# A change to a kernel

A Trainium2 kernel in Tile for eight cores. Each change is traced through the code before it is run; then its result is given, and at the end why.

## The inputs

From the reference program:

~~~python
kernel_name = 'mk_hybrid_d1_jaxref_r8_0e1078'
~~~

The reference program's inputs, by name, type and shape, before any split over the cores:

~~~text
L0_attn_a_x: bfloat16 [16, 256, 128]
L0_attn_a_Wqkv: bfloat16 [384, 128]
L0_attn_a_bqkv: bfloat16 [384]
L0_attn_a_Wproj: bfloat16 [128, 128]
L0_attn_a_bproj: bfloat16 [128]
L0_attn_a_qn_w: bfloat16 [8]
L0_attn_a_kn_w: bfloat16 [8]
L0_attn_b_Wq: bfloat16 [128, 128]
L0_attn_b_Wk: bfloat16 [128, 128]
L0_attn_b_Wv: bfloat16 [128, 128]
L0_attn_b_Wo: bfloat16 [128, 128]
L0_attn_b_lambda_q1: bfloat16 [8]
L0_attn_b_lambda_k1: bfloat16 [8]
L0_attn_b_lambda_q2: bfloat16 [8]
L0_attn_b_lambda_k2: bfloat16 [8]
L0_ffn_gate_w: bfloat16 [8, 128]
L0_ffn_w1: bfloat16 [8, 128, 128]
L0_ffn_w2: bfloat16 [8, 128, 128]
L0_ffn_w3: bfloat16 [8, 128, 128]
L0_ffn_w1s: bfloat16 [1, 128, 128]
L0_ffn_w2s: bfloat16 [1, 128, 128]
L0_ffn_w3s: bfloat16 [1, 128, 128]
~~~

## The kernel

This version passes the check below.

~~~python
import contextlib
import math
import numpy as np
import ml_dtypes
from concourse import mybir
import concourse.bass as bass
import heapq
F32 = mybir.dt.float32
BF16 = mybir.dt.bfloat16
AF = mybir.ActivationFunctionType
OP = mybir.AluOpType
AX = mybir.AxisListType
LAMBDA_INIT = 0.8 - 0.6 * math.exp(-0.3 * 1)
P = 128
def input_shard_spec():
    return {"L0_attn_a_x": (("core_a", "core_b", "hbm"), None, None)}
def _rope_tables():
    T, d = 256, 8
    inv_freq = 1.0 / 10000.0 ** (np.arange(0, d, 2, dtype=np.float64) / d)
    pos = np.arange(T, dtype=np.float64)
    freqs = np.repeat(pos[:, None] * inv_freq[None, :], 2, axis=-1)
    sv = (np.arange(0, d, 2, dtype=np.float64) + 0.4 * d) / (1.4 * d)
    power = (pos - T // 2) / 512.0
    scale = sv[None, :] ** power[:, None]
    scale = np.concatenate([scale, scale], axis=-1)
    sc = d ** -0.5
    cq, sq = np.cos(freqs) * scale * sc, np.sin(freqs) * scale * sc
    ck, sk = np.cos(freqs) / scale, np.sin(freqs) / scale
    tile = lambda a: np.tile(a.T, (16, 1))
    c = np.concatenate([tile(cq), tile(ck)], axis=1)
    s = np.concatenate([tile(sq), tile(sk)], axis=1)
    return np.concatenate([c, s], axis=1).astype(np.float32)
def bc_(ap, dim, n):
    sh = list(ap.shape)
    sh[dim] = n
    return ap.broadcast_to(sh)
def kernel(tc, ins, outs):
    nc = tc.nc
    out = outs[0]
    ident_d = nc.inline_tensor(np.eye(P).astype(ml_dtypes.bfloat16), name="ident_c")
    rope_d = nc.inline_tensor(_rope_tables(), name="rope_c")
    m16 = np.repeat((np.arange(P)[:, None] // 8 == np.arange(16)[None, :]).astype(np.float32), P, axis=1)
    mask_d = nc.inline_tensor(m16.astype(ml_dtypes.bfloat16), name="mask_c")
    with contextlib.ExitStack() as stack, tc.sbuf_pool(name="const", bufs=1) as cp, \
         tc.sbuf_pool(name="pexp", bufs=8) as pp, \
         tc.psum_pool(name="psc", bufs=3) as psc, \
         tc.psum_pool(name="ph", bufs=3) as ph, \
         tc.psum_pool(name="pac", bufs=1) as pac:
        every = [cp.tile([P, 8, P], BF16, name=f"every{i}") for i in range(4)]
        mine = [cp.tile([P, P], BF16, name=f"mine{i}") for i in range(4)]
        cc = stack.enter_context(tc.collective(replica_groups=[list(range(8))], shared_outs=[e[:] for e in every], sems=4))
        xb = cp.tile([P, 4, P], BF16, name="xb")
        ident = cp.tile([P, P], BF16, name="ident")
        mask = cp.tile([P, 16, P], BF16, name="mask")
        wqkv_r = cp.tile([P, 3, P], BF16, name="wqkv_r")
        wsq_r = cp.tile([P, 5, P], BF16, name="wsq_r")
        gate_r = cp.tile([8, P], BF16, name="gate_r")
        w1 = cp.tile([P, 9, P], BF16, name="w1")
        w3 = cp.tile([P, 9, P], BF16, name="w3")
        w2 = cp.tile([P, 9, P], BF16, name="w2")
        brow = cp.tile([1, 384], BF16, name="brow")
        bpb = cp.tile([P, P], BF16, name="bpb")
        nw = cp.tile([P, 2], BF16, name="nw")
        lam4 = cp.tile([P, 4, 8], BF16, name="lam4")
        rope = cp.tile([P, 2, 512], F32, name="rope")
        nc.scalar.preload_act_table_set("natural_log_exp_and_others")
        x = ins["L0_attn_a_x"]
        nc.sync.dma_start(out=xb[:, 0:2], in_=x[0].rearrange("(t p) d -> p t d", p=P))
        nc.sync.dma_start(out=ident[:], in_=ident_d[:, :])
        nc.scalar.dma_start(out=wqkv_r[:], in_=ins["L0_attn_a_Wqkv"].rearrange("(g p) d -> p g d", p=P))
        nc.sync.dma_start(out=brow[:], in_=ins["L0_attn_a_bqkv"][:].unsqueeze(0))
        for i, k in enumerate(("qn_w", "kn_w")):
            nc.scalar.dma_start(out=nw[:, i:i + 1], in_=ins["L0_attn_a_" + k][:].partition_broadcast(16).unsqueeze(2))
        nc.sync.dma_start(out=mask[:], in_=mask_d.rearrange("p (h q) -> p h q", h=16))
        nc.sync.dma_start(out=xb[:, 2:4], in_=x[1].rearrange("(t p) d -> p t d", p=P))
        nc.sync.dma_start(out=wsq_r[:, 0], in_=ins["L0_attn_a_Wproj"][:, :])
        nc.sync.dma_start(out=gate_r[:], in_=ins["L0_ffn_gate_w"][:, :])
        nc.gpsimd.dma_start(out=bpb[:], in_=ins["L0_attn_a_bproj"][:].partition_broadcast(P))
        nc.sync.dma_start(out=w1[:, 8:9], in_=ins["L0_ffn_w1s"].rearrange("e i o -> i e o"))
        nc.sync.dma_start(out=w3[:, 8:9], in_=ins["L0_ffn_w3s"].rearrange("e i o -> i e o"))
        nc.sync.dma_start(out=w1[:, 0:8], in_=ins["L0_ffn_w1"].rearrange("e i o -> i e o"))
        nc.sync.dma_start(out=w3[:, 0:8], in_=ins["L0_ffn_w3"].rearrange("e i o -> i e o"))
        nc.sync.dma_start(out=w2[:, 8:9], in_=ins["L0_ffn_w2s"].rearrange("e i o -> i e o"))
        nc.sync.dma_start(out=w2[:, 0:8], in_=ins["L0_ffn_w2"].rearrange("e i o -> i e o"))
        for i, k in enumerate(("Wq", "Wk", "Wv", "Wo")):
            nc.sync.dma_start(out=wsq_r[:, 1 + i], in_=ins["L0_attn_b_" + k][:, :])
        for i, k in enumerate(("q1", "k1", "q2", "k2")):
            nc.gpsimd.dma_start(out=lam4[:, i], in_=ins["L0_attn_b_lambda_" + k][:].partition_broadcast(P))
        nc.sync.dma_start(out=rope[:], in_=rope_d.rearrange("p (a b) -> p a b", a=2))
        eps5 = cp.tile([P, 1], F32, name="eps5")
        eps6 = cp.tile([P, 1], F32, name="eps6")
        nc.vector.memset(eps5[:], 1e-5)
        nc.vector.memset(eps6[:], 1e-6)
        ones_r = cp.tile([1, P], BF16, name="ones_r")
        nc.vector.memset(ones_r[:], 1.0)
        mhalf = cp.tile([P, 8], F32, name="mhalf")
        nc.vector.memset(mhalf[:], -0.5)
        va = [cp.tile([P, 2, 16, 9], BF16, name=f"va{b}") for b in range(2)]
        vb = [cp.tile([P, 2, 16, 17], BF16, name=f"vb{b}") for b in range(2)]
        for b in range(2):
            nc.vector.memset(va[b][:], 1.0)
        for b in range(2):
            nc.gpsimd.memset(vb[b][:], 1.0)
        wqkvT = cp.tile([P, 384], BF16, name="wqkvT")
        wpT = cp.tile([P, 136], BF16, name="wpT")
        wbT = cp.tile([P, 4, P], BF16, name="wbT")
        wrT = cp.tile([P, 2, P], BF16, name="wrT")
        gwq = cp.tile([P, 1], F32, name="gwq")
        lam = cp.tile([P, 1], F32, name="lam")
        xbp = cp.tile([P, 4, P], F32, name="xbp")
        U = [(b, t) for b in range(2) for t in range(2)]
        mmb = pac.tile([P, 4, P], F32, name="mmb")
        mmf = lambda u: mmb[:, u]
        mmh = lambda u: mmb[:, u].bitcast(BF16)[:, 0:P]
        x1 = [cp.tile([P, P], F32, name=f"x1_{u}") for u in range(4)]
        x2 = [cp.tile([P, P], F32, name=f"x2_{u}") for u in range(4)]
        x3 = [cp.tile([P, P], F32, name=f"x3_{u}") for u in range(4)]
        def T(u, shape, dt, name):
            return cp.tile(shape, dt, name=name, tag=f"{name}_{u}")
        def transpose_block(srcs, dst):
            n = len(srcs)
            ps = ph.tile([P, 512], BF16, name="ps_w", tag="h")
            for i, s in enumerate(srcs):
                nc.tensor.transpose(ps[:, i * P:i * P + s.shape[0]], s, ident[0:s.shape[0], 0:s.shape[0]])
            w = (n - 1) * P + srcs[-1].shape[0]
            nc.vector.tensor_copy(dst, ps[:, 0:w])
        marks = {}
        def late():
            with tc.issue_after(marks["s0"].ins):
                transpose_block([wsq_r[:, 0], gate_r[:, :]], wpT[:])
            nc.gpsimd.tensor_tensor(out=xbp[:], in0=xb[:], in1=bc_(bpb[:].unsqueeze(1), 1, 4), op=OP.add)
            yield lambda: "s1" in marks
            with tc.issue_after(marks["s1"].ins):
                transpose_block([wsq_r[:, 1 + i] for i in range(4)], wbT[:].rearrange("p a b -> p (a b)"))
            nc.gpsimd.tensor_scalar(out=wbT[:, 3], in0=wbT[:, 3], scalar1=1.0 - LAMBDA_INIT, scalar2=0.0, op0=OP.mult, op1=OP.add)
            src = wbT[:, 0:2].rearrange("p a (c t) -> p a c t", t=2)
            dst = wrT[:].rearrange("p a (c t) -> p a c t", t=2)
            nc.gpsimd.tensor_scalar(out=dst[:, :, :, 0], in0=src[:, :, :, 1], scalar1=-1.0, scalar2=0.0, op0=OP.mult, op1=OP.add)
            nc.gpsimd.tensor_copy(dst[:, :, :, 1], src[:, :, :, 0])
            yield 1.0
            lp = cp.tile([P, 2, 8], F32, name="lp")
            l4 = lam4[:].rearrange("p (a c) d -> p a c d", c=2)
            nc.gpsimd.tensor_tensor(out=lp[:], in0=l4[:, :, 0], in1=l4[:, :, 1], op=OP.mult)
            ls = cp.tile([P, 2], F32, name="ls")
            l4b = cp.tile([P, 2, 4], F32, name="l4b")
            l2b = cp.tile([P, 2, 2], F32, name="l2b")
            nc.gpsimd.tensor_tensor(out=l4b[:], in0=lp[:, :, 0:4], in1=lp[:, :, 4:8], op=OP.add)
            nc.gpsimd.tensor_tensor(out=l2b[:], in0=l4b[:, :, 0:2], in1=l4b[:, :, 2:4], op=OP.add)
            nc.gpsimd.tensor_tensor(out=ls[:], in0=l2b[:, :, 0], in1=l2b[:, :, 1], op=OP.add)
            yield 0.5
            le = cp.tile([P, 2], F32, name="le")
            nc.scalar.activation(le[:], ls[:], AF.Exp)
            yield 0.5
            nc.gpsimd.tensor_tensor(out=lam[:], in0=le[:, 1:2], in1=le[:, 0:1], op=OP.subtract)
            nc.gpsimd.tensor_scalar(out=lam[:], in0=lam[:], scalar1=-LAMBDA_INIT, scalar2=None, op0=OP.add)
        def ln_T(u, src, dstT):
            st = T(u, [P, 6], F32, "st")
            mv = T(u, [P, 2], F32, "mv")
            nc.vector.bn_stats(st[:], src)
            nc.vector.bn_aggr(mv[:], st[:])
            ve = T(u, [P, 1], F32, "ve")
            rs = T(u, [P, 1], F32, "rs")
            nc.vector.tensor_scalar(out=ve[:], in0=mv[:, 1:2], scalar1=1e-5, scalar2=None, op0=OP.add)
            yield 0.9
            nc.gpsimd.tensor_tensor(out=rs[:], in0=ve[:], in1=mhalf[:, 0:1], op=OP.pow)
            yield 0.8
            xn = T(u, [P, P], BF16, "xn")
            nc.vector.tensor_scalar(out=xn[:], in0=src, scalar1=mv[:, 0:1], scalar2=rs[:, 0:1], op0=OP.subtract, op1=OP.mult)
            yield 0.4
            nc.tensor.transpose(mmh(u), xn[:], ident[:])
            yield 0.4
            nc.vector.tensor_copy(dstT, mmh(u))
            yield 0.4
        def proj(u, at, w, resid, dst):
            nc.tensor.transpose(mmh(u), at, ident[:])
            yield 0.4
            aT = T(u, [P, P], BF16, "aT")
            nc.vector.tensor_copy(aT[:], mmh(u))
            yield 0.4
            nc.tensor.matmul(mmf(u), lhsT=aT[:], rhs=w, start=True, stop=True)
            yield 0.4
            nc.vector.tensor_tensor(out=dst, in0=mmf(u), in1=resid, op=OP.add)
            yield 0.4
        def unit(u, qT, kT, v, width, post):
            qM = T(u, [P, 16, P], BF16, "qM")
            if u == 0 and width == 9:
                for j in range(4):
                    nc.vector.tensor_tensor(out=qM[:, 4 * j:4 * j + 4], in0=bc_(qT.unsqueeze(1), 1, 4), in1=mask[:, 4 * j:4 * j + 4], op=OP.mult)
            else:
                nc.vector.tensor_tensor(out=qM[:], in0=bc_(qT.unsqueeze(1), 1, 16), in1=mask[:], op=OP.mult)
            yield 0.1
            pv = pac.tile([P, 16, width], F32, name="pv", tag="pv")
            Es = {}
            def score(c):
                S = psc.tile([P, 4, P], F32, name="S", tag="S")
                hq, kt = c // 2, c % 2
                mi = nc.tensor.matmul(S[:].rearrange("p a b -> p (a b)"), lhsT=kT[:, kt * P:(kt + 1) * P], rhs=qM[:, 4 * hq:4 * hq + 4].rearrange("p a b -> p (a b)"), start=True, stop=True)
                if width == 9 and c == 7:
                    marks[f's{u}'] = mi
                return S
            def pvs(hq):
                for i in range(4):
                    h = 4 * hq + i
                    for kt in range(2):
                        nc.tensor.matmul(pv[:, h], lhsT=Es[2 * hq + kt][:, i], rhs=v[:, kt, h], start=kt == 0, stop=kt == 1)
            Ss = {c: score(c) for c in range(2)}
            for c in range(8):
                if c + 2 < 8:
                    Ss[c + 2] = score(c + 2)
                E = pp.tile([P, 4, P], BF16, name="E", tag="E")
                nc.scalar.activation(E[:], Ss.pop(c)[:], AF.Exp)
                Es[c] = E
                if c >= 2 and c % 2 == 0:
                    pvs(c // 2 - 1)
                if c == 7:
                    pvs(3)
                yield 0.58
            if width == 9 and u == 0:
                add(late(), 0.0)
            add(post(u, pv), 0.3)
        qTs, kTs, done = {}, {}, set()
        def prep_a(b):
            tg = f"b{b}"
            us = (2 * b, 2 * b + 1)
            mv = T(tg, [P, 2, 2], F32, "mva")
            for t in range(2):
                st = T(us[t], [P, 6], F32, "st")
                nc.vector.bn_stats(st[:], xb[:, us[t]])
                nc.vector.bn_aggr(mv[:, t], st[:])
            yield 0.3
            rsl = T(tg, [P, 2], F32, "rsl")
            nc.scalar.activation(rsl[:], mv[:, :, 1], AF.Ln, bias=eps5[:, 0:1])
            nc.scalar.activation(rsl[:], rsl[:], AF.Exp, scale=-0.5)
            yield 0.6
            xT = T(tg, [P, 256], BF16, "xTa")
            pt0 = ph.tile([P, 256], BF16, name="pt0", tag="h")
            for t in range(2):
                xn = T(us[t], [P, P], BF16, "xn")
                nc.vector.tensor_scalar(out=xn[:], in0=xb[:, us[t]], scalar1=mv[:, t, 0:1], scalar2=rsl[:, t:t + 1], op0=OP.subtract, op1=OP.mult)
                nc.tensor.transpose(pt0[:, t * P:(t + 1) * P], xn[:], ident[:])
            yield 0.6
            nc.vector.tensor_copy(xT[:], pt0[:])
            if b == 0:
                transpose_block([wqkv_r[:, i] for i in range(3)], wqkvT[:])
            yield 0.6
            pqs = []
            sq = T(tg, [P, 2, 256], F32, "asq")
            ms = T(tg, [P, 64], F32, "ams")
            rs = T(tg, [P, 64], F32, "ars")
            for t in range(2):
                pq = ph.tile([P, 384], F32, name="pq", tag="h")
                nc.tensor.matmul(pq[:], lhsT=ones_r[:], rhs=brow[:], start=True, stop=False)
                nc.tensor.matmul(pq[:], lhsT=xT[:, t * P:(t + 1) * P], rhs=wqkvT[:], start=False, stop=True)
                nc.scalar.activation(sq[:, t], pq[:, 0:256], AF.Square)
                pqs.append(pq)
            yield 1.0
            for t in range(2):
                nc.vector.tensor_reduce(out=ms[:, 32 * t:32 * t + 32], in_=sq[:, t].rearrange("p (h d) -> p h d", d=8), axis=AX.X, op=OP.add)
            yield 0.7
            nc.scalar.activation(rs[:], ms[:], AF.Ln, scale=0.125, bias=eps6[:, 0:1])
            nc.scalar.activation(rs[:], rs[:], AF.Exp, scale=-0.5)
            yield 0.6
            qk = T(tg, [P, 2, 256], BF16, "aqk")
            pt = ph.tile([P, 2, 256], BF16, name="ptqk", tag="h")
            for t in range(2):
                qi = nc.vector.tensor_tensor(out=qk[:, t].rearrange("p (h d) -> p h d", d=8), in0=pqs[t][:, 0:256].rearrange("p (h d) -> p h d", d=8),
                                        in1=bc_(rs[:, 32 * t:32 * t + 32].unsqueeze(2), 2, 8), op=OP.mult)
                for i in range(2):
                    nc.tensor.transpose(pt[:, i, t * P:(t + 1) * P], qk[:, t, i * P:(i + 1) * P], ident[:])
                nc.scalar.copy(va[b][:, t, :, 0:8], pqs[t][:, 256:384].rearrange("p (h d) -> p h d", d=8))
            yield 1.0
            if b == 0:
                with tc.issue_after(qi.ins):
                    nc.vector.scalar_tensor_tensor(out=gwq[:], in0=nw[:, 0:1], scalar=8.0 ** -0.5, in1=nw[:, 1:2], op0=OP.mult, op1=OP.mult)
            qT = T(tg, [P, 256], BF16, "qT")
            nc.vector.tensor_scalar(out=qT[:], in0=pt[:, 0], scalar1=gwq[:, 0:1], scalar2=None, op0=OP.mult)
            kT = T(tg, [P, 256], BF16, "kT")
            nc.scalar.copy(kT[:], pt[:, 1])
            qTs[b], kTs[b] = qT, kT
            yield 0.3
            done.add(("a", b))
        def ffn(u, xin, dst, tail=False):
            xT = T(u, [P, P], BF16, "xTf")
            yield from ln_T(u, xin, xT[:])
            g = T(u, [P, 9, P], BF16, "g")
            th = T(u, [P, 9, P], BF16, "th")
            h3 = T(u, [P, 9, P], BF16, "h3")
            uu = T(u, [P, 9, P], BF16, "uu")
            def experts(e0, n, xin_of):
                hl = ph.tile([P, 512], F32, name="hl", tag="h")
                h = hl[:, 0:n * 256].rearrange("p (n a b) -> p n a b", n=n, a=2)
                for i in range(n):
                    nc.tensor.matmul(h[:, i, 0], lhsT=w1[:, e0 + i], rhs=xin_of(e0 + i), start=True, stop=True)
                    nc.tensor.matmul(h[:, i, 1], lhsT=w3[:, e0 + i], rhs=xin_of(e0 + i), start=True, stop=True)
                sl = slice(e0, e0 + n)
                nc.scalar.activation(th[:, sl], h[:, :, 0], AF.Tanh, scale=0.5)
                nc.scalar.copy(h3[:, sl], h[:, :, 1])
                nc.vector.scalar_tensor_tensor(out=uu[:, sl], in0=th[:, sl], scalar=1.0, in1=h[:, :, 0], op0=OP.add, op1=OP.mult)
                (nc.vector if tail else nc.gpsimd).tensor_tensor(out=g[:, sl], in0=uu[:, sl], in1=h3[:, sl], op=OP.mult)
            lg = mmf(u)[:, 64:72]
            nc.tensor.matmul(lg, lhsT=xT[:], rhs=wpT[:, P:P + 8], start=True, stop=True)
            yield 0.3
            mx = T(u, [P, 8], F32, "mx")
            nc.vector.max(mx[:], lg)
            nm = T(u, [P, 1], F32, "nm")
            nc.vector.tensor_scalar(out=nm[:], in0=mx[:, 0:1], scalar1=-1.0, scalar2=None, op0=OP.mult)
            yield 0.5
            ex = T(u, [P, 8], F32, "ex")
            sm = T(u, [P, 1], F32, "sm")
            nc.scalar.activation(ex[:], lg, AF.Exp, bias=nm[:, 0:1], accum_out=sm[:])
            yield 0.5
            mk = T(u, [P, 8], F32, "mk")
            nc.vector.scalar_tensor_tensor(out=mk[:], in0=lg, scalar=mx[:, 1:2], in1=ex[:], op0=OP.is_ge, op1=OP.mult)
            rc = T(u, [P, 1], F32, "rc")
            nc.vector.reciprocal(rc[:], sm[:])
            sc = T(u, [P, 8], BF16, "sc")
            nc.vector.tensor_scalar(out=sc[:], in0=mk[:], scalar1=rc[:, 0:1], scalar2=None, op0=OP.mult)
            experts(8, 1, lambda e: xT[:])
            yield 0.7
            xe = T(u, [P, 8, P], BF16, "xe")
            for ep in range(2):
                bc = ph.tile([P, 4, P], F32, name="bc", tag="h")
                for i in range(4):
                    nc.tensor.matmul(bc[:, i], lhsT=bc_(sc[:, 4 * ep + i:4 * ep + i + 1], 1, P), rhs=ident[:], start=True, stop=True)
                nc.vector.tensor_tensor(out=xe[:, 4 * ep:4 * ep + 4], in0=bc[:], in1=bc_(xT[:].unsqueeze(1), 1, 4), op=OP.mult)
                yield 0.7
            for ep in range(4):
                experts(2 * ep, 2, lambda e: xe[:, e])
                yield 0.8
            yield 1.5
            y = ph.tile([P, P], F32, name="y", tag="h")
            for i, e in enumerate([8, 0, 1, 2, 3, 4, 5, 6, 7]):
                nc.tensor.matmul(y[:], lhsT=g[:, e], rhs=w2[:, e], start=i == 0, stop=i == 8)
            yield 0.3
            nc.vector.scalar_tensor_tensor(out=dst, in0=y[:], scalar=0.5, in1=xin, op0=OP.mult, op1=OP.add)
            yield 0.3
        xTbs = [cp.tile([P, 256], BF16, name=f"xTb{b}") for b in range(2)]
        def prep_b(b):
            xT = xTbs[b]
            m = []
            for i, (wsrc, tab) in enumerate(((wbT, 0), (wrT, 1))):
                pc = ph.tile([P, 512], F32, name="pc", tag="h")
                for j in range(2):
                    nc.tensor.matmul(pc[:, j * 256:(j + 1) * 256], lhsT=wsrc[:, j], rhs=xT[:], start=True, stop=True)
                mi = T(f"b{b}{i}", [P, 512], BF16, "m1")
                nc.vector.tensor_tensor(out=mi[:], in0=pc[:], in1=rope[:, tab], op=OP.mult)
                m.append(mi)
                yield 0.4
            qk = T(f"b{b}", [P, 512], BF16, "qkb")
            nc.vector.tensor_tensor(out=qk[:], in0=m[0][:], in1=m[1][:], op=OP.add)
            pvv = ph.tile([P, 2, P], F32, name="pvv", tag="h")
            for t in range(2):
                nc.tensor.matmul(pvv[:, t], lhsT=xT[:, t * P:(t + 1) * P], rhs=wbT[:, 2], start=True, stop=True)
            vd = vb[b][:].rearrange("p t (h c) d -> p t h c d", c=2)
            pvr = pvv[:].rearrange("p t (h d) -> p t h d", d=16)
            nc.scalar.copy(vd[:, :, :, 0, 0:16], pvr)
            nc.scalar.mul(vd[:, :, :, 1, 0:16], pvr, lam[:, 0:1])
            qTs[b], kTs[b] = qk, qk[:, 256:512]
            yield 0.8
            done.add(("b", b))
        def side_a(u, pv):
            rec = T(u, [P, 16], F32, "rec")
            nc.vector.reciprocal(rec[:], pv[:, :, 8])
            at = T(u, [P, P], BF16, "at")
            nc.vector.tensor_tensor(out=at[:].rearrange("p (h d) -> p h d", d=8), in0=pv[:, :, 0:8], in1=bc_(rec[:].unsqueeze(2), 2, 8), op=OP.mult)
            yield 0.7
            yield from proj(u, at[:], wpT[:, 0:P], xbp[:, u], x1[u][:])
            yield from ffn(u, x1[u][:], x2[u][:])
            yield from ln_T(u, x2[u][:], xTbs[u // 2][:, (u % 2) * P:(u % 2 + 1) * P])
            if u % 2 == 1:
                yield lambda: ("ln", u - 1) in done
                yield from prep_b(u // 2)
            else:
                done.add(("ln", u))
        def side_b(u, pv):
            rec = T(u, [P, 16], F32, "rec")
            nc.vector.reciprocal(rec[:], pv[:, :, 16])
            m = T(u, [P, 16, 16], F32, "m")
            nc.vector.tensor_tensor(out=m[:], in0=pv[:, :, 0:16], in1=bc_(rec[:].unsqueeze(2), 2, 16), op=OP.mult)
            d = T(u, [P, 8, 16], F32, "d")
            mm = m[:].rearrange("p (h c) d -> p h c d", c=2)
            nc.vector.tensor_tensor(out=d[:], in0=mm[:, :, 0], in1=mm[:, :, 1], op=OP.add)
            yield 1.0
            sq = T(u, [P, 8, 16], F32, "sqb")
            nc.vector.tensor_tensor(out=sq[:], in0=d[:], in1=d[:], op=OP.mult)
            ms = T(u, [P, 8], F32, "msb")
            nc.vector.tensor_reduce(out=ms[:], in_=sq[:], axis=AX.X, op=OP.add)
            nc.vector.tensor_scalar(out=ms[:], in0=ms[:], scalar1=1.0 / 16, scalar2=1e-5, op0=OP.mult, op1=OP.add)
            yield 1.0
            rs = T(u, [P, 8], F32, "rsb")
            nc.gpsimd.tensor_tensor(out=rs[:], in0=ms[:], in1=mhalf[:, 0:8], op=OP.pow)
            yield 2.0
            at = T(u, [P, P], BF16, "at")
            nc.vector.tensor_tensor(out=at[:].rearrange("p (h d) -> p h d", d=16), in0=d[:], in1=bc_(rs[:].unsqueeze(2), 2, 16), op=OP.mult)
            yield 0.4
            yield from proj(u, at[:], wbT[:, 3], x2[u][:], x3[u][:])
            yield from ffn(u, x3[u][:], mine[u][:], tail=u == 3)
            cc.remote_dma_broadcast_einops(every[u][:], mine[u][:], remote_sem=cc.sems[u], repeat="R p f -> S p R f")
        heap = []
        seq = [0]
        now = [0.0]
        def add(gen, dt=0.0):
            seq[0] += 1
            heapq.heappush(heap, (now[0] + dt, seq[0], gen))
        def main():
            for ph_, v, width, post in (("a", va, 9, side_a), ("b", vb, 17, side_b)):
                for u in range(4):
                    b, t = divmod(u, 2)
                    yield lambda: (ph_, b) in done
                    yield from unit(u, qTs[b][:, t * P:(t + 1) * P], kTs[b], v[b], width, post)
        add(prep_a(0))
        add(prep_a(1), 3.0)
        add(main(), 5.0)
        pend = {}
        while heap:
            t0, s_, gen = heapq.heappop(heap)
            now[0] = t0
            if s_ in pend:
                if not pend[s_]():
                    heapq.heappush(heap, (t0 + 0.2, s_, gen))
                    continue
                del pend[s_]
            try:
                r = next(gen)
            except StopIteration:
                continue
            if callable(r):
                pend[s_] = r
                r = 0.0
            heapq.heappush(heap, (t0 + r, s_, gen))
        o = out.rearrange("(r u p) d -> u p r d", u=4, p=P) if len(out.shape) == 2 else out.rearrange("(r b) (t p) d -> b t p r d", b=2, p=P)
        for u in range(4):
            cc.wait_inc(cc.sems[u], 16, acquire=[every[u][:]])
            nc.sync.dma_start(out=o[u // 2, u % 2], in_=every[u][:])
~~~

## The check

Each version is built for the chip and then run in the instruction-level simulator with its race detector on. The run must end, and the outputs must be finite and agree with the reference within bounds. A version can fail by a data race, a semaphore race, a deadlock, NaN or inf, wrong values, a read of memory that it has not written, or a refusal by the build. The simulator fills memory that was never written with NaN and refuses most reads of bytes that still belong to an earlier tile. Tile gives a tile its slot at its first write; tiles of one tag take their slots in the order in which the code first writes them, while other ready work may be reordered; a deadlock over slots is found when the kernel is built.

## Change 1, to the kernel above

~~~diff
--- before.py
+++ after.py
@@ -128,6 +128,7 @@
         def late():
             with tc.issue_after(marks["s0"].ins):
                 transpose_block([wsq_r[:, 0], gate_r[:, :]], wpT[:])
+            nc.gpsimd.tensor_scalar(out=wpT[:, P:P + 8], in0=wpT[:, P:P + 8], scalar1=-1.0, scalar2=0.0, op0=OP.mult, op1=OP.add)
             nc.gpsimd.tensor_tensor(out=xbp[:], in0=xb[:], in1=bc_(bpb[:].unsqueeze(1), 1, 4), op=OP.add)
             yield lambda: "s1" in marks
             with tc.issue_after(marks["s1"].ins):
@@ -158,24 +159,23 @@
             mv = T(u, [P, 2], F32, "mv")
             nc.vector.bn_stats(st[:], src)
             nc.vector.bn_aggr(mv[:], st[:])
-            ve = T(u, [P, 1], F32, "ve")
             rs = T(u, [P, 1], F32, "rs")
-            nc.vector.tensor_scalar(out=ve[:], in0=mv[:, 1:2], scalar1=1e-5, scalar2=None, op0=OP.add)
-            yield 0.9
-            nc.gpsimd.tensor_tensor(out=rs[:], in0=ve[:], in1=mhalf[:, 0:1], op=OP.pow)
-            yield 0.8
+            yield 0.6
+            nc.scalar.activation(rs[:], mv[:, 1:2], AF.Ln, bias=eps5[:, 0:1])
+            nc.scalar.activation(rs[:], rs[:], AF.Exp, scale=-0.5)
+            yield 0.6
             xn = T(u, [P, P], BF16, "xn")
             nc.vector.tensor_scalar(out=xn[:], in0=src, scalar1=mv[:, 0:1], scalar2=rs[:, 0:1], op0=OP.subtract, op1=OP.mult)
             yield 0.4
             nc.tensor.transpose(mmh(u), xn[:], ident[:])
             yield 0.4
-            nc.vector.tensor_copy(dstT, mmh(u))
+            nc.scalar.copy(dstT, mmh(u))
             yield 0.4
         def proj(u, at, w, resid, dst):
             nc.tensor.transpose(mmh(u), at, ident[:])
             yield 0.4
             aT = T(u, [P, P], BF16, "aT")
-            nc.vector.tensor_copy(aT[:], mmh(u))
+            nc.scalar.copy(aT[:], mmh(u))
             yield 0.4
             nc.tensor.matmul(mmf(u), lhsT=aT[:], rhs=w, start=True, stop=True)
             yield 0.4
@@ -293,28 +293,24 @@
                     nc.tensor.matmul(h[:, i, 0], lhsT=w1[:, e0 + i], rhs=xin_of(e0 + i), start=True, stop=True)
                     nc.tensor.matmul(h[:, i, 1], lhsT=w3[:, e0 + i], rhs=xin_of(e0 + i), start=True, stop=True)
                 sl = slice(e0, e0 + n)
-                nc.scalar.activation(th[:, sl], h[:, :, 0], AF.Tanh, scale=0.5)
+                nc.scalar.activation(th[:, sl], h[:, :, 0], AF.Exp, scale=-1.0)
                 nc.scalar.copy(h3[:, sl], h[:, :, 1])
-                nc.vector.scalar_tensor_tensor(out=uu[:, sl], in0=th[:, sl], scalar=1.0, in1=h[:, :, 0], op0=OP.add, op1=OP.mult)
-                (nc.vector if tail else nc.gpsimd).tensor_tensor(out=g[:, sl], in0=uu[:, sl], in1=h3[:, sl], op=OP.mult)
+                nc.vector.scalar_tensor_tensor(out=uu[:, sl], in0=th[:, sl], scalar=1.0, in1=h[:, :, 0], op0=OP.add, op1=OP.divide)
+                (nc.vector if tail else nc.gpsimd).tensor_tensor(out=g[:, sl], in0=h3[:, sl], in1=uu[:, sl], op=OP.divide)
             lg = mmf(u)[:, 64:72]
             nc.tensor.matmul(lg, lhsT=xT[:], rhs=wpT[:, P:P + 8], start=True, stop=True)
             yield 0.3
             mx = T(u, [P, 8], F32, "mx")
             nc.vector.max(mx[:], lg)
-            nm = T(u, [P, 1], F32, "nm")
-            nc.vector.tensor_scalar(out=nm[:], in0=mx[:, 0:1], scalar1=-1.0, scalar2=None, op0=OP.mult)
-            yield 0.5
+            yield 0.3
             ex = T(u, [P, 8], F32, "ex")
             sm = T(u, [P, 1], F32, "sm")
-            nc.scalar.activation(ex[:], lg, AF.Exp, bias=nm[:, 0:1], accum_out=sm[:])
+            nc.scalar.activation(ex[:], lg, AF.Exp, scale=-1.0, bias=mx[:, 7:8], accum_out=sm[:])
             yield 0.5
             mk = T(u, [P, 8], F32, "mk")
-            nc.vector.scalar_tensor_tensor(out=mk[:], in0=lg, scalar=mx[:, 1:2], in1=ex[:], op0=OP.is_ge, op1=OP.mult)
-            rc = T(u, [P, 1], F32, "rc")
-            nc.vector.reciprocal(rc[:], sm[:])
+            nc.vector.scalar_tensor_tensor(out=mk[:], in0=lg, scalar=mx[:, 6:7], in1=ex[:], op0=OP.is_le, op1=OP.mult)
             sc = T(u, [P, 8], BF16, "sc")
-            nc.vector.tensor_scalar(out=sc[:], in0=mk[:], scalar1=rc[:, 0:1], scalar2=None, op0=OP.mult)
+            nc.vector.tensor_scalar(out=sc[:], in0=mk[:], scalar1=sm[:, 0:1], scalar2=None, op0=OP.divide)
             experts(8, 1, lambda e: xT[:])
             yield 0.7
             xe = T(u, [P, 8, P], BF16, "xe")
@@ -332,7 +328,7 @@
             for i, e in enumerate([8, 0, 1, 2, 3, 4, 5, 6, 7]):
                 nc.tensor.matmul(y[:], lhsT=g[:, e], rhs=w2[:, e], start=i == 0, stop=i == 8)
             yield 0.3
-            nc.vector.scalar_tensor_tensor(out=dst, in0=y[:], scalar=0.5, in1=xin, op0=OP.mult, op1=OP.add)
+            nc.vector.tensor_tensor(out=dst, in0=y[:], in1=xin, op=OP.add)
             yield 0.3
         xTbs = [cp.tile([P, 256], BF16, name=f"xTb{b}") for b in range(2)]
         def prep_b(b):
@@ -385,11 +381,11 @@
             nc.vector.tensor_tensor(out=sq[:], in0=d[:], in1=d[:], op=OP.mult)
             ms = T(u, [P, 8], F32, "msb")
             nc.vector.tensor_reduce(out=ms[:], in_=sq[:], axis=AX.X, op=OP.add)
-            nc.vector.tensor_scalar(out=ms[:], in0=ms[:], scalar1=1.0 / 16, scalar2=1e-5, op0=OP.mult, op1=OP.add)
             yield 1.0
             rs = T(u, [P, 8], F32, "rsb")
-            nc.gpsimd.tensor_tensor(out=rs[:], in0=ms[:], in1=mhalf[:, 0:8], op=OP.pow)
-            yield 2.0
+            nc.scalar.activation(rs[:], ms[:], AF.Ln, scale=1.0 / 16, bias=eps5[:, 0:1])
+            nc.scalar.activation(rs[:], rs[:], AF.Exp, scale=-0.5)
+            yield 0.8
             at = T(u, [P, P], BF16, "at")
             nc.vector.tensor_tensor(out=at[:].rearrange("p (h d) -> p h d", d=16), in0=d[:], in1=bc_(rs[:].unsqueeze(2), 2, 16), op=OP.mult)
             yield 0.4
~~~

### Trace

1. The diff, hunk by hunk.
- `late()`: a gpsimd `tensor_scalar` multiplies `wpT[:, P:P + 8]`, the transposed gate weights, by -1 in place.
- `ln_T`: `ve` and the gpsimd `pow` go. Two scalar activations (Ln with bias `eps5`, Exp with scale -0.5) write `rs`. The copy out of `mmh(u)` moves from vector to scalar.
- `proj`: the copy of `mmh(u)` into `aT` moves from vector to scalar.
- `experts`: `th` becomes exp(-h), `uu` becomes (th + 1) / h, and `g` becomes h3 / uu.
- Gate: `nm` and `rc` go. The Exp uses scale -1 with bias `mx[:, 7:8]`. The mask uses `is_le` against `mx[:, 6:7]`. `sc` divides by `sm`.
- End of `ffn`: the 0.5 factor is dropped.
- `side_b`: the mean, eps and `pow` become Ln and Exp on scalar.
No tag, pool, collective semaphore or tile shape changes, and the [P, 1] tags of `ve`, `nm` and `rc`, one of each per unit, disappear, so space only shrinks.

2. The negation. `transpose_block([wsq_r[:, 0], gate_r[:, :]], wpT[:])` writes all 136 columns (w = 128 + 8) on vector, and the new line then reads and rewrites columns 128 to 135 on gpsimd. Does any reader come earlier in the code? `unit` runs `add(late(), 0.0)` before `add(post(u, pv), 0.3)`, so for u = 0 the first segment of `late` is traced before `side_a(0)`. The first reader of the gate columns is `rhs=wpT[:, P:P + 8]` in `ffn`, later still, and Tile records the dependency. Both operands are in SBUF, so gpsimd may touch them. The negation happens once, since `late` is added only for `u == 0` with `width == 9`; both FFN rounds share the one negated copy.

3. Gate arithmetic. Let l be the old logits; the PSUM region `lg` now holds -l. `nc.vector.max` gives the eight values in descending order, so `mx[:, 7]` = -max(l) and `mx[:, 6]` = -(second largest l). Exp of -1 * lg + mx[7] is exp(l - max l), at most 1, and `sm` is at least 1. `is_le` against `mx[:, 6:7]` keeps -l <= -(second largest), the top two. Eight logits fill all eight places of `mx`, so index 7 is written. Dividing by `sm` equals multiplying by its reciprocal, and no zero divisor arises. The arithmetic of this hunk is sound.

4. LayerNorm. `rs` = exp(-0.5 * ln(var + 1e-5)), the same as (var + 1e-5)^-0.5. `eps5` is memset in the prologue, and `mv[:, 1:2]` is written by `bn_aggr`. The in-place second activation is scalar after scalar with a Tile-tracked dependency. In `side_b`, `scale=1.0 / 16` and `bias=eps5` reproduce ms/16 + 1e-5; `ms` holds a sum of squares, so the Ln argument is positive. Both functions are in the preloaded set, as the Trainium skill's page on ScalarE activation LUTs states for `natural_log_exp_and_others`.

5. Copies on scalar out of `mmb`. ScalarE may read PSUM at any dtype with element alignment. `mmb` is 4 * 128 * 4 = 2048 bytes, one bank, shared by four units. Could a scalar read for one unit collide with a TensorE write for another? Tile serializes two engines in one bank of one tensor, and the transposes and matmuls there are each a single complete group. The suspicion closes.

6. SiLU rewrite, algebra first. uu = (1 + e^-h) / h and g = h3 / uu = h3 * h / (1 + e^-h), which is silu(h) * h3. The old product was h * (1 + tanh(h/2)) * h3, twice that, with 0.5 at the end; dropping the 0.5 matches. For generic h the rewrite is right. `th` in bf16 stays finite unless h is below about -88. The order of operands in `scalar_tensor_tensor` is (in0 op0 scalar) op1 in1, as the passing `mk` line shows, so h is the divisor.

7. What values can the divisor h take? Question: can h be exactly 0? For the shared expert, `experts(8, 1, lambda e: xT[:])`, h is a dense product of a normalized row and should not vanish. For e = 0 to 7, `xin_of` is `xe[:, e]`, written by `in0=bc[:], in1=bc_(xT[:].unsqueeze(1), 1, 4), op=OP.mult`. `bc[:, i]` broadcasts `sc` for expert e along the tokens: the matmul of a column of `sc` spread over 128 columns with `ident` gives sc[token, e] in every partition.
For a token that does not select e, `is_le` gives 0, `mk` = 0, `sc` = 0 / sm = 0, and `bc` is a sum of zeros. Then the whole column of `xe` for that token is zero.

8. Follow that column. First trip, ep = 0, experts 0 and 1: each token has two chosen experts of eight (ties aside), so most token columns are zero for an expert. The matmul `lhsT=w1[:, e0 + i], rhs=xin_of(e0 + i)` gives h = 0 in all 128 partitions of such a column. `th` = exp(0) = 1. `uu` = (1 + 1) / 0 = inf, stored in the bf16 tile `uu`, which has an infinity. ep = 1, 2 and 3 behave alike: for every token six of eight expert columns yield infinities, in each of the units.

9. Does it reach the output? h3 is also exactly 0, from `w3` against the same zero column, so `g` = 0 / inf = 0 by IEEE rules, and `y` would stay finite. The old form gave 2 * 0 = 0 with no infinity. So an infinity certainly arises on the way in `uu`, whereas the final value would be right if infinities in intermediates were tolerated. The check names NaN or inf as a failure without confining it to the outputs in that list; its first clause requires finite outputs. The Trainium skill does not say how the engine's divide treats a zero divisor.

10. Remaining places. gpsimd divide reads `h3` and `uu` from SBUF, both written earlier in the same call. For u = 3 of round b, `tail` puts it on vector. Removing `nm` and `rc` leaves no reader of them. `mhalf` is left unread, which harms nothing.

11. Weighing. Ordering, slots, the gate's arithmetic and norm all close. The one fault met is the division by h in `uu`, certain on every schedule because unselected experts give exact zeros, first at ep = 0 of unit 0 in the first FFN. The forecast is an infinity on the way; the remaining chance of a pass lies in 0 / inf coming back to 0 and only the outputs being tested.

Verdict before the run: it produces NaN or inf (chance of passing: 33 in 100).

### Result

The version was refused by the build.

~~~text
AssertionError: tensor_tensor on nc.gpsimd: divide with in0 dt.bfloat16, in1 dt.bfloat16 and out dt.bfloat16 has no Pool-engine datapath: with a floating-point out the Pool engine runs only pow, or add, subtract and mult on floating-point inputs (neuron-cc: NCC_IBIR766 "the Pool engine only supports pow/add/subtract/mult for float TensorTensor", or NCC_IXCG966 / NCC_IXCG083 when in0 is a 32- or 64-bit integer); use nc.vector.tensor_tensor
~~~

## Trying a fix

The message refuses a `tensor_tensor` on `nc.gpsimd` with `divide` and three bf16 operands: the Pool engine runs only pow, add, subtract and mult there. In `experts`, `g`, `h3` and `uu` are bf16, and `(nc.vector if tail else nc.gpsimd)` picks gpsimd whenever `tail` is false. Change 1 turned that line's mult into `OP.divide`; step 10 looked only at its inputs. No other printed gpsimd line divides. A repair must leave Pool a legal operation and keep the Exp form of SiLU. Moving the divide alone to vector would keep `uu` = (1 + 1) / 0 for unselected experts. Forming 1 + exp(-h) first, dividing h by it on vector and multiplying by `h3` mends the refusal and that zero divisor together.

~~~diff
--- before.py
+++ after.py
@@ -284,5 +284,5 @@
             yield from ln_T(u, xin, xT[:])
             g = T(u, [P, 9, P], BF16, "g")
-            th = T(u, [P, 9, P], BF16, "th")
+            th = T(u, [P, 9, P], F32, "th")
             h3 = T(u, [P, 9, P], BF16, "h3")
             uu = T(u, [P, 9, P], BF16, "uu")
@@ -296,6 +296,7 @@
                 nc.scalar.activation(th[:, sl], h[:, :, 0], AF.Exp, scale=-1.0)
                 nc.scalar.copy(h3[:, sl], h[:, :, 1])
-                nc.vector.scalar_tensor_tensor(out=uu[:, sl], in0=th[:, sl], scalar=1.0, in1=h[:, :, 0], op0=OP.add, op1=OP.divide)
-                (nc.vector if tail else nc.gpsimd).tensor_tensor(out=g[:, sl], in0=h3[:, sl], in1=uu[:, sl], op=OP.divide)
+                (nc.vector if tail else nc.gpsimd).tensor_scalar(out=th[:, sl], in0=th[:, sl], scalar1=1.0, scalar2=None, op0=OP.add)
+                nc.vector.tensor_tensor(out=uu[:, sl], in0=h[:, :, 0], in1=th[:, sl], op=OP.divide)
+                (nc.vector if tail else nc.gpsimd).tensor_tensor(out=g[:, sl], in0=uu[:, sl], in1=h3[:, sl], op=OP.mult)
             lg = mmf(u)[:, 64:72]
             nc.tensor.matmul(lg, lhsT=xT[:], rhs=wpT[:, P:P + 8], start=True, stop=True)
~~~

Pool now adds and multiplies floats only, and the vector divide reads one PSUM operand. Its divisor is at least 1, so h = 0 gives 0 / 2 = 0. Making `th` F32 avoids a bf16 rounding of the sum and adds 9216 bytes per partition over four units, which fits. The `hl` slot now also waits for Pool's add, which needs nothing later. A small risk remains in values or in a later operation not yet built. Chance of passing: 87 in 100.

The patched version stopped with an error in the simulator.

~~~text
concourse.bass_interp.WorkerFailure: Worker process crashed during simulation: 1 (exit code 1), 2 (exit code 1), 3 (exit code 1), 4 (exit code 1), 5 (exit code 1), 6 (exit code 1), 7 (exit code 1), 8 (exit code 1)
Worker 1 raised NotImplementedError: DVE TensorTensor wait:S[Pool_88]>=14 out=[dt.bfloat16@uu_498_set+1024:[[1152, 128], [1, 128]]] in=[dt.float32@hl_532_set:[[512, 128], [1, 128]], dt.float32@th_496_set+1024:[[1152, 128], [1, 128]]] op=AluOpType.divide  update:S[DVE_88]++1 layer=timed_kernel: divide has no VectorE implementation on trn2 (neuron-cc rejects it); use GpSimd
(The other workers' errors are in this exception's `raised`, and on stderr.)
~~~

### A second try, on top of the first

The first fault is gone: the build now accepts the Pool operations. The first patch fell short, because it put its divide on another engine that lacks one. Worker 1 stops at a DVE TensorTensor with `divide`, out `uu` at element offset 1024, in0 from `hl` and in1 from `th`. Offset 1024 is 8 * 128, so this is the shared expert of `experts(8, 1, ...)`. The message says that divide has no VectorE implementation on trn2; GpSimd cannot help, since `hl` is in PSUM and the build refused its floating-point divide. A repair must multiply by a reciprocal: `nc.vector.reciprocal` already serves `rec`. The `sc` line of change 1 uses vector divide too, and likely falls under the same rule, so it needs the reciprocal of `sm` again.

~~~diff
--- before.py
+++ after.py
@@ -297,5 +297,6 @@
                 nc.scalar.copy(h3[:, sl], h[:, :, 1])
                 (nc.vector if tail else nc.gpsimd).tensor_scalar(out=th[:, sl], in0=th[:, sl], scalar1=1.0, scalar2=None, op0=OP.add)
-                nc.vector.tensor_tensor(out=uu[:, sl], in0=h[:, :, 0], in1=th[:, sl], op=OP.divide)
+                nc.vector.reciprocal(th[:, sl], th[:, sl])
+                nc.vector.tensor_tensor(out=uu[:, sl], in0=h[:, :, 0], in1=th[:, sl], op=OP.mult)
                 (nc.vector if tail else nc.gpsimd).tensor_tensor(out=g[:, sl], in0=uu[:, sl], in1=h3[:, sl], op=OP.mult)
             lg = mmf(u)[:, 64:72]
@@ -312,5 +313,7 @@
             nc.vector.scalar_tensor_tensor(out=mk[:], in0=lg, scalar=mx[:, 6:7], in1=ex[:], op0=OP.is_le, op1=OP.mult)
             sc = T(u, [P, 8], BF16, "sc")
-            nc.vector.tensor_scalar(out=sc[:], in0=mk[:], scalar1=sm[:, 0:1], scalar2=None, op0=OP.divide)
+            rc = T(u, [P, 1], F32, "rc")
+            nc.vector.reciprocal(rc[:], sm[:])
+            nc.vector.tensor_scalar(out=sc[:], in0=mk[:], scalar1=rc[:, 0:1], scalar2=None, op0=OP.mult)
             experts(8, 1, lambda e: xT[:])
             yield 0.7
~~~

No divide is left on any engine. The reciprocal reads `th`, which is 1 + exp(-h) in F32 and at least 1, so it is finite, and h = 0 still gives 0. It works in place at equal addresses, and Tile orders it after Pool's add and before the product. `rc` adds only a [P, 1] tile per unit. What remains is a fault that the early stop hid, such as a value outside the bounds or an unforeseen operand rule. Chance of passing: 88 in 100.

The patched version passed the check.

The run confirms the recipe of reciprocal and product, with Pool adding and multiplying; the patched version was not run on a chip. The patch cures the fault and keeps the Exp form of SiLU, the negated gate and the missing 0.5. It gives up the removal of `rc` and adds a Pool or vector add and a vector reciprocal per `experts` call. No run tested the `sc` hunk alone, so its need is not proven.

## Why change 1 failed

The rule comes from the first message: with a floating-point output the Pool engine's `tensor_tensor` runs only pow, or add, subtract and mult on floating-point inputs. The build stops while tracing that instruction, before any value is computed. `side_a` calls `ffn` with the default `tail`, so the first FFN traced takes the gpsimd branch. The passing kernel had the same engine choice and was protected by `OP.mult`.

The first try showed a second rule, which its message gives: divide has no VectorE implementation on trn2, and neuron-cc rejects it. Here the build let the instruction through and the simulator refused it. The instruction named is a `tensor_tensor`. The message's reason speaks of divide in general, so it may also cover the `scalar_tensor_tensor` divide that change 1 wrote for `uu`, which was never simulated. Whether it covers the `tensor_scalar` divide for `sc` is open: the first patched version still held that line, before the refused instruction in the code, and the run did not stop at it. Tile may reorder ready work, so the run does not show whether that line had been reached. Before the change neither line held a divide.

On a chip. The build refuses this version, so no program exists and nothing reaches a chip.

The trace in hindsight. Step 10 went wrong: "gpsimd divide reads `h3` and `uu` from SBUF, both written earlier in the same call." It checked memory and producers, and assumed that the engine has a divide for bf16. The printed code offered the cue: every gpsimd `tensor_tensor` in the passing kernel uses add, subtract, mult or pow, and the diff brings in divide. The passing kernel has no divide on vector either, and steps 3 and 6 checked only the arithmetic of the divides there.

Step 9 is false where it says that an infinity certainly arises in `uu`, and step 11 where it calls the division by h the one fault met, certain on every schedule, and lets the verdict rest on it: the build refusal precedes any value, so the infinity was never computed. The patched version cannot form it, since it multiplies h by the reciprocal of 1 + exp(-h).

Step 8's count of two chosen experts of eight holds, ties aside. So does step 3's arithmetic for the negated gate; the patched version keeps the negation, `mx[:, 7:8]` and `is_le`, and changes only how `sc` is divided by `sm`.

To carry over. When a change gives an elementwise instruction a new operator, check that operator against each engine the line can select and its dtypes: gpsimd `tensor_tensor` with a floating-point output takes pow, add, subtract or mult, and vector `tensor_tensor` has no divide on trn2, so multiply by a reciprocal.
